# A change to a kernel

A Trainium2 kernel in raw Bass. Each change is traced through the code before it is run; then its result is given, and at the end why.

## The inputs

The reference program's inputs, by name, type and shape:

~~~text
x: float32 [8, 1024, 128]
adj: float32 [1024, 1024]
L0_gnn_W1: float32 [256, 128]
L0_gnn_b1: float32 [256]
L0_gnn_g1: float32 [256]
L0_gnn_be1: float32 [256]
L0_gnn_W2: float32 [128, 256]
L0_gnn_b2: float32 [128]
L0_gnn_g2: float32 [128]
L0_gnn_be2: float32 [128]
L1_gnn_W: float32 [128, 128]
L1_gnn_b_lin: float32 [128]
L1_gnn_b: float32 [128]
L2_gnn_W1: float32 [128, 128]
L2_gnn_b1: float32 [128]
L2_gnn_W2: float32 [128, 128]
L2_gnn_b2: float32 [128]
L3_gnn_W: float32 [128, 128]
L3_gnn_a: float32 [256, 1]
~~~

## The kernel

This version passes the check below. Parts that the changes do not touch are left out, as marked.

~~~python
from contextlib import ExitStack, contextmanager
import concourse.bass as bass
from concourse import mybir
ALU = mybir.AluOpType
ACT = mybir.ActivationFunctionType
F32 = mybir.dt.float32
BF16 = mybir.dt.bfloat16
AX_X = mybir.AxisListType.X
P = 128
N = 1024
NT = N // P
RETIRED = []
# ... lines 13 to 21 left out
def load_adjacency(nc, S, adj, tag="0"):
    with semaphore(nc, "adj_loaded" + tag) as adj_loaded, nc.Block() as block:
# ... lines 24 to 29 left out
def build_constants(nc, S):
    with semaphore(nc, "filled") as filled, semaphore(nc, "selected") as selected, nc.Block() as block:
        @block.gpsimd
        def _(pool):
# ... lines 34 to 36 left out
            nc.gpsimd.affine_select(out=S["ident"][:, :], in_=S["ident"][:, :], compare_op=ALU.not_equal, fill=1.0,
                                    base=0, pattern=[[-1, P]], channel_multiplier=1).then_inc(selected, 1)
# ... lines 39 to 41 left out
def clear_reflectors(nc, S):
    with semaphore(nc, "v_cleared") as v_cleared, nc.Block() as block:
# ... lines 44 to 47 left out
def build_laplacian(nc, S, gcn=False):
    A, L, ident = S["adj"], S["L"], S["ident"]
    with ExitStack() as ctx:
        tag = "g" if gcn else "l"
        sem = lambda n: ctx.enter_context(semaphore(nc, tag + n))
        turned = [ctx.enter_context(nc.psum_tensor(f"{tag}lap_turned{k}", [P, 2, 512], F32)) for k in range(2)]
# ... lines 54 to 60 left out
        chain = sem("lap_chain")
# ... lines 62 to 73 left out
                last = nc.tensor.matmul(drow[:, t // 4, (t % 4) * P:(t % 4) * P + P], S["ones"][:, :], dg[:, t, :],
                                        start=True, stop=True)
# ... lines 76 to 86 left out
            def link(ins):
                n[0] += 1
                ins.then_inc(chain, 1)
                dve.wait_ge(chain, n[0])
# ... lines 91 to 128 left out
NB_P = 16
PADC = 3 * NB_P + 16
XC = N + 3 * NB_P + 1
def tridiagonalise(nc, S):
    A, V, ident, ones = S["L"], S["V"], S["ident"], S["ones"]
    dB, eB, hinv = S["dB"], S["eB"], S["hinv"]
    with ExitStack() as ctx:
        sem = lambda n: ctx.enter_context(semaphore(nc, "tri_" + n))
        sb = lambda n, s, d=F32: ctx.enter_context(nc.sbuf_tensor("tri_" + n, s, d))
# ... lines 138 to 143 left out
        pair = sb("pair", [P, NB_P, 2]); inv = sb("inv", [P, 2])
# ... lines 145 to 161 left out
        step_ranges = [range(numbers[i], numbers[j - 1] + 1) for i, j in zip(starts, starts[1:] + [len(numbers)])]
        panel_done, saved, window_ready, turned, turned_copied, prod_ready, updated, start_ready, low_ready, last_ready = map(
# ... lines 164 to 169 left out
        def chunks(b):
            T = NT - b
            return [(m, c0, min(512, T * P - c0)) for m in range(T) for c0 in range(0, T * P, 512)]
        per_chunks = [len(chunks(bd[0])) if k != last_body else 0 for k, bd in enumerate(bodies)]
        count = [bd[2] for bd in bodies]
# ... lines 175 to 181 left out
        def _(pool):
# ... lines 183 to 189 left out
            nc.gpsimd.affine_select(out=low[:, :], in_=low[:, :], compare_op=ALU.is_gt, fill=0.0, base=0,
                                    pattern=[[-1, P]], channel_multiplier=1).then_inc(low_ready, 1)
            for k, (b, it0, cnt, s0, s1) in enumerate(bodies):
                T = NT - b
# ... lines 194 to 211 left out
        def _(pe):
# ... lines 213 to 217 left out
            for k, (b, it0, cnt, s0, s1) in enumerate(bodies):
                T = NT - b
# ... lines 220 to 279 left out
        def _(act):
            act.wait_ge(low_ready, 7)
            for k, (b, it0, cnt, s0, s1) in enumerate(bodies):
                T = NT - b
                with act.Fori(0, cnt) as it:
# ... lines 285 to 294 left out
                    for s in range(s0, s1):
                        r = s - s0
                        act.wait_ge(norm_ready, r + 1)
                        nc.scalar.activation(mu[:, :], sigma, ACT.Sqrt, bias=tiny[:, :]).then_inc(root_ready, 1)
                        act.wait_ge(s4_ready, r + 1)
                        nc.scalar.activation(sM[:, b:NT], half_M[:, s, 0:T], ACT.Copy, scale=s4[:, s:s + 1]).then_inc(sM_ready, 1)
                        act.wait_ge(xm_ready, r + 1)
                        act.wait_ge(inv_ready, r + 1)
                        nc.scalar.activation(vm[:, b:NT], xm[:, b:NT], ACT.Copy, scale=inv[:, 1:2]).then_inc(vm_ready, 1)
                    act.wait_ge(panel_done, pn + 1)
                    W = s1 - s0
                    j0 = i0 + (s0 - 1)
                    nc.scalar.activation(V[:, b:NT, bass.ds(j0, W)], A[:, b:NT, N + s0:N + s1], ACT.Copy).then_inc(saved, 1)
                    nc.scalar.activation(eB[:, bass.ds(j0, W)], eS[:, s0:s1], ACT.Copy, scale=2.0).then_inc(saved, 1)
                    nc.scalar.activation(hinv[:, bass.ds(j0, W)], tauS[:, s0:s1], ACT.Copy).then_inc(saved, 1)
                    nc.scalar.activation(DS[:, bass.ds(i0 + s0, W)], dS[:, s0:s1], ACT.Copy).then_inc(saved, 1)
                    if k != last_body:
                        act.wait_ge(turned, pn * 2 + 1)
# ... lines 313 to 317 left out
        def _(dve):
            V_ = nc.vector
# ... lines 320 to 330 left out
            for k, (b, it0, cnt, s0, s1) in enumerate(bodies):
                T = NT - b
                act_t = slice(b, NT)
                with dve.Fori(0, cnt) as it:
                    pn = it + panels_before[k]
                    links = 0
                    def mark(ins):
                        nonlocal links
                        links += 1
                        ins.then_inc(chain, 1)
                        return links
                    def after(m):
                        dve.wait_ge(chain, m)
                    dve.wait_ge(window_ready, pn + 1)
                    for s in range(s0, s1):
                        r = s - s0
                        X = xcol(b); H_ = Hw[:, s, 0:T]; z = zS[:, s, 0:T]
                        c3 = lambda a: a[:, b * 2 * NB_P:b * 2 * NB_P + T * 2 * s].rearrange("p (t f s) -> p t f s", f=2, s=s)
                        spread = lambda a: a.rearrange("p (f s) -> p f s", f=2)[:, :, 0:s].unsqueeze(1).broadcast_to([P, T, 2, s])
# ... lines 350 to 354 left out
                        V_.tensor_tensor_reduce(out=x2[:, act_t], in0=X, in1=X, scale=1.0, scalar=0.0, op0=ALU.mult, op1=ALU.add,
                                                accum_out=part[:, 0:1]).then_inc(norm_part, 1)
# ... lines 357 to 362 left out
                        kk = mark(V_.reciprocal(rt[:, :], mu[:, :]))
                        ins = V_.tensor_scalar(f1, pivot(s)[:, 1:2], pivot(s)[:, 1:2], sigma, ALU.mult, ALU.is_lt)
# ... lines 365 to 368 left out
                        else:
                            ins.then_inc(Bn_ready, 1)
                        after(kk)
                        kk = mark(V_.scalar_tensor_tensor(out=S2[:, :], in0=rt[:, :], scalar=sigma, in1=mu[:, :], op0=ALU.mult, op1=ALU.add))
# ... lines 373 to 376 left out
                        kk = mark(V_.scalar_tensor_tensor(out=pair[:, s, :], in0=S2[:, :].broadcast_to([P, 2]), scalar=sg[:, :], in1=pivot(s), op0=ALU.mult, op1=ALU.add))
                        if s:
                            dve.wait_ge(coefs_ready, r + 1 if s0 else r)
                            k_c = mark(V_.tensor_tensor(c3(prodc), v_w(b)[:, :, :, 0:s], spread(coefs), ALU.mult))
                        after(kk)
                        V_.reciprocal(inv[:, :], pair[:, s, :]).then_inc(inv_ready, 1)
                        if s:
                            after(k_b)
                            V_.tensor_tensor(BnS[:, s, 0:T], Cw[:, act_t, s], rowsum[:, act_t], ALU.add).then_inc(Bn_ready, 1)
                            after(k_c)
                            k_c = mark(V_.tensor_reduce(corr[:, act_t], c3(prodc), mybir.AxisListType.XY, ALU.add))
# ... lines 388 to 391 left out
                        k_t = mark(V_.scalar_tensor_tensor(out=gx[:, act_t], in0=X, scalar=inv[:, 0:1], in1=H_, op0=ALU.mult, op1=ALU.add))
                        k_t = turn()
                        after(k_t)
                        if s:
                            k_t = mark(V_.tensor_tensor(tm, trc, corr[:, act_t], ALU.add))
                            after(k_t)
                        dve.wait_ge(s4_ready, r + 1)
                        V_.scalar_tensor_tensor(out=x3[:, act_t], in0=tm, scalar=c4, in1=gx[:, act_t], op0=ALU.mult, op1=ALU.mult,
                                                accum_out=kp[:, 0:1]).then_inc(kappa_part, 1)
                        dve.wait_ge(sM_ready, r + 1)
                        kk = mark(V_.tensor_tensor(qa[:, act_t], tm, sM[:, act_t], ALU.mult))
                        dve.wait_ge(pool_step, 3 * r + 3)
                        V_.scalar_tensor_tensor(out=z, in0=tm, scalar=c4, in1=fB[:, act_t], op0=ALU.mult, op1=ALU.add).then_inc(z_ready, 1)
                        after(kk)
                        kk = mark(V_.tensor_tensor(q[:, act_t], qa[:, act_t], Bc[:, act_t], ALU.add))
                        dve.wait_ge(vm_ready, r + 1)
                        dve.wait_ge(kappa_ready, r + 1)
                        after(kk)
                        V_.scalar_tensor_tensor(out=X, in0=vm[:, act_t], scalar=kappa(s), in1=q[:, act_t], op0=ALU.mult, op1=ALU.subtract).then_inc(x_ready, 1)
                        dve.wait_ge(v_ready, r + 1)
                        dve.wait_ge(c_ready, r + 1)
                        V_.scalar_tensor_tensor(out=wcol(b, s), in0=vcol(b, s), scalar=c_sum, in1=z, op0=ALU.mult, op1=ALU.subtract).then_inc(w_ready, 1)
# ... lines 414 to 416 left out
                    kk = mark(V_.tensor_tensor(eS[:, s0:s1], pair[:, s0:s1, 1], fl[:, s0:s1], ALU.mult))
                    mark(V_.tensor_tensor(dq[:, f0:s1], zS[:, f0:s1, 0], BnS[:, f0:s1, 0], ALU.subtract))
                    if s0 == 0:
                        mark(V_.tensor_tensor(dq[:, 0:1], zS[:, 0, 0:1], Cw[:, b, 0:1], ALU.subtract))
                    kd = mark(V_.tensor_tensor(tauS[:, s0:s1], pair[:, s0:s1, 1], s4[:, s0:s1], ALU.mult))
                    after(kk)
                    kk = mark(V_.tensor_tensor(eS[:, s0:s1], pivots, eS[:, s0:s1], ALU.subtract))
                    after(kd)
                    V_.scalar_tensor_tensor(out=dS[:, s0:s1], in0=kappas, scalar=2.0, in1=dq[:, s0:s1], op0=ALU.mult, op1=ALU.subtract).then_inc(panel_done, 1)
                    if k == last_body:
                        continue
# ... lines 428 to 439 stand in the diff
                        V_.tensor_tensor(a, a, ring[i % 4][:, 0:w], ALU.add).then_inc(updated, 1)
                    dve.wait_ge(saved, pn * 4 + 5)
            b = NT - 1
            L_ = NB_P - 1
            c3 = prodb[:, 0:2 * L_].rearrange("p (f s) -> p f s", f=2)
            dve.wait_ge(rows_ready, L_)
            dve.wait_ge(x_ready, L_)
            dve.wait_ge(w_ready, L_)
            dve.wait_ge(saved, 4 * sum(count) + 1)
            V_.tensor_tensor(c3, v_w(b)[:, 0, :, 0:L_], rows.rearrange("p (f s) -> p f s", f=2)[:, :, 0:L_], ALU.mult).then_inc(last_ready, 1)
# ... lines 450 to 453 left out
            V_.scalar_tensor_tensor(out=part[:, 0:1], in0=A[:, b, XC:XC + 1], scalar=2.0, in1=ident[:, P - 1:P], op0=ALU.mult, op1=ALU.mult)
            dve.wait_ge(last_ready, 3)
            V_.tensor_tensor(DS[:, :].rearrange("p (t m) -> p t m", m=P), DS[:, :].rearrange("p (t m) -> p t m", m=P), ident[:, :].unsqueeze(1).broadcast_to([P, NT, P]),
# ... lines 457 to 468 left out
def norm_relu(nc, S, tag):
    x, h = S["x"], S["h"]
    with ExitStack() as ctx:
        sem = lambda n: ctx.enter_context(semaphore(nc, f"ln{tag}_" + n))
        sb = lambda n, s: ctx.enter_context(nc.sbuf_tensor(f"ln{tag}_" + n, s, F32))
        tot = sb("tot", [P, GR]); mean = sb("mean", [P, GR]); ss = sb("ss", [P, GR]); var = sb("var", [P, GR])
        root = sb("root", [P, GR]); inv = sb("inv", [P, GR]); sq = sb("sq", [P, 2, NT, D])
        chain, centred, squared, summed, var_ready, root_ready = map(
            sem, ("chain", "centred", "squared", "summed", "var_ready", "root_ready"))
        block = ctx.enter_context(nc.Block())
        bc = lambda a, k=D: a.unsqueeze(2).broadcast_to([P, a.shape[1], k])
# ... lines 480 to 489 left out
        def _(dve):
            V = nc.vector
            n = [0]
            def link(ins):
                n[0] += 1
                ins.then_inc(chain, 1)
                dve.wait_ge(chain, n[0])
            link(V.reduce_sum(tot[:, :], x[:, :, :], axis=AX_X))
            link(V.tensor_scalar(mean[:, :], tot[:, :], 1.0 / D, None, ALU.mult))
            def square_sum(b):
                dve.wait_ge(squared, b + 1)
                V.reduce_sum(ss[:, b * NT:(b + 1) * NT], sq[:, b % 2, :, :], axis=AX_X).then_inc(summed, 1)
            for b in range(NB):
                g = slice(b * NT, (b + 1) * NT)
                V.tensor_tensor(h[:, g, :], x[:, g, :], bc(mean[:, g]), ALU.subtract).then_inc(centred, 1)
# ... lines 505 to 519 left out
def load_rows(nc, S, x):
    with semaphore(nc, "x_loaded") as x_loaded, nc.Block() as block:
# ... lines 522 to 526 left out
def store_rows(nc, S, out):
    with semaphore(nc, "out_stored") as out_stored, nc.Block() as block:
# ... lines 529 to 533 left out
def gcn_layer(nc, S, prm):
    x, h, aT = S["x"], S["h"], S["aT"]
    F2, CH, NC = 2, 512, 2 * NB
    with ExitStack() as ctx:
        sem = lambda n: ctx.enter_context(semaphore(nc, "gcn_" + n))
        sb = lambda n, s: ctx.enter_context(nc.sbuf_tensor("gcn_" + n, s, F32))
# ... lines 540 to 547 left out
        (loaded, w_turned, w_ready, hb_ready, agg_done, agg_copied, z_done, z_copied, z_stat, chain, var_ready, root_ready,
         aff_ready, relu_done, o_done, o_copied, y_done, t_done, t_added) = map(sem, (
# ... lines 550 to 562 left out
        def _(pool):
            pool.sem_inc(agg_done, 2)
            with pool.Fori(0, NB) as b:
                pool.wait_ge(agg_done, 2 * b + 2)
                nc.gpsimd.tensor_copy(hb[:, :, :], h[:, bass.ds(b * NT, NT), :]).then_inc(hb_ready, 1)
# ... lines 568 to 571 left out
                nc.tensor.transpose(psT[0][:, f, :], w1[:, f, :], S["ident"][:, :]).then_inc(w_turned, 1)
                nc.tensor.transpose(psT[0][:, 2 + f, :], w2[:, f * P:(f + 1) * P], S["ident"][:, :]).then_inc(w_turned, 1)
# ... lines 574 to 598 left out
                    last = nc.tensor.transpose(psT[i % 2][:, s, :], z[:, 0, i * CH + s * P:i * CH + (s + 1) * P], S["ident"][:, :])
# ... lines 600 to 604 left out
        def _(act):
# ... lines 606 to 608 left out
            with act.Fori(0, NB) as b:
# ... lines 610 to 613 left out
                for c in range(2):
                    for f in range(F2):
                        act.wait_ge(z_done, 4 * b + (2 * c + f + 5))
                        nc.scalar.activation(z[:, f, bass.ds(b * N + c * CH, CH)], psZ[2 * c + f][:, :], ACT.Identity,
                                             bias=vec[:, 0, f:f + 1]).then_inc(z_copied, 1)
# ... lines 619 to 638 left out
            def link(ins):
                n[0] += 1
                ins.then_inc(chain, 1)
                dve.wait_ge(chain, n[0])
# ... lines 643 to 678 left out
def attention_layer(nc, S, prm, dot):
    x, h, adj, ident = S["x"], S["h"], S["adj"], S["ident"]
    tag = "dot_" if dot else "gat_"
    T = NT
    with ExitStack() as ctx:
        sem = lambda n: ctx.enter_context(semaphore(nc, tag + n))
        sb = lambda n, s: ctx.enter_context(nc.sbuf_tensor(tag + n, s, F32))
# ... lines 686 to 807 left out
        def _(dve):
# ... lines 809 to 813 left out
                V.tensor_scalar(rep[:, :], S["ones"][:, :], cols[:, 1:2], None, ALU.mult).then_inc(rep_ready, 1)
                V.tensor_scalar(adj[:, :, :], adj[:, :, :], 0.0, -1e30, ALU.is_equal, ALU.mult).then_inc(chain, 1)
            dve.wait_ge(chain, 1)
            LINKS = 4 * T if dot else 4 * T
            with dve.Fori(0, NB) as b:
                k = [1]
                def link(ins):
                    k[0] += 1
                    ins.then_inc(chain, 1)
                    dve.wait_ge(chain, b * LINKS + k[0])
# ... lines 824 to 831 left out
                def process(t):
# ... lines 833 to 842 left out
                    else:
# ... lines 844 to 848 left out
                        V.tensor_tensor_reduce(out=st, in0=m[:, :], in1=adj[:, t, :], scale=1.0, scalar=-3e38, op0=ALU.add, op1=ALU.max,
                                               accum_out=mx[:, t:t + 1]).then_inc(z_read, 1)
# ... lines 851 to 867 left out
def spectral_layer(nc, S, prm):
    x, h, U, UT = S["x"], S["h"], S["U"], S["UT"]
    with ExitStack() as ctx:
        sem = lambda n: ctx.enter_context(semaphore(nc, "spec_" + n))
        sb = lambda n, s: ctx.enter_context(nc.sbuf_tensor("spec_" + n, s, F32))
# ... lines 873 to 947 left out
def turn_matrix(nc, S, src, dst, tag):
    with ExitStack() as ctx:
# ... lines 950 to 959 left out
                    last = nc.tensor.transpose(pst[t % 4][:, s // 4, (s % 4) * P:(s % 4 + 1) * P], src[:, s, t * P:(t + 1) * P], S["ident"][:, :])
                last.then_inc(done, 1)
        @block.scalar
        def _(act):
            for t in range(0, NT, 2):
                act.wait_ge(done, t + 1)
                nc.scalar.activation(dst[:, t, :], flat(pst[t % 4][:, :, :]), ACT.Copy).then_inc(copied[0], 1)
# ... lines 967 to 971 left out
def back_transform(nc, S):
    V_, U = S["V"], S["U"]
    with ExitStack() as ctx:
        sem = lambda n: ctx.enter_context(semaphore(nc, "bt_" + n))
        sb = lambda n, s: ctx.enter_context(nc.sbuf_tensor("bt_" + n, s, F32))
# ... lines 977 to 981 left out
        rooted, scaled, gram_done, tri_ready, chain, mm, cp, vt_done, vt_copied, c_done, c_copied, u_done, u_sub, sel = (sem(k) for k in names)
        ident = S["ident"]
# ... lines 984 to 1032 left out
        def _(pool):
            for b in range(NT):
                nc.gpsimd.tensor_copy(one[:, b, :], ident[:, :]).then_inc(sel, 1)
            pool.wait_ge(chain, 1)
            nc.gpsimd.affine_select(out=lowP[:, 0, :, :], in_=inv[:, 1, :, :], compare_op=ALU.is_gt, fill=0.0, base=0,
                                    pattern=[[0, NT], [-1, P]], channel_multiplier=1).then_inc(tri_ready, 1)
            nc.gpsimd.affine_select(out=upN[:, 0, :, :], in_=inv[:, 1, :, :], compare_op=ALU.is_gt, fill=0.0, base=0,
                                    pattern=[[0, NT], [1, P]], channel_multiplier=-1).then_inc(tri_ready, 1)
        @block.scalar
        def _(act):
            nc.scalar.activation(root[:, :], S["hinv"][:, :], ACT.Sqrt).then_inc(rooted, 1)
            for i, b in enumerate(reversed(range(NT))):
                act.wait_ge(vt_done, i + 1)
                nc.scalar.activation(vT[:, i % 2, b * P:N], flat(psG[0][:, :, :])[:, b * P:N], ACT.Copy).then_inc(vt_copied, 1)
        @block.vector
        def _(dve):
# ... lines 1049 to 1052 left out
            V.reciprocal(c1[:, :], c1[:, :]).then_inc(rooted, 1)
# ... lines 1054 to 1060 left out
            V.tensor_tensor(V_[:, :, :], V_[:, :, :], root[:, :].unsqueeze(1).broadcast_to([P, NT, N]), ALU.mult).then_inc(scaled, 1)
# ... lines 1062 to 1065 left out
            V.tensor_tensor(inv[:, 0, :, :], one[:, :, :], lowP[:, 0, :, :], ALU.subtract).then_inc(tri_ready, 1)
# ... lines 1067 to 1071 left out
                V.tensor_copy(upN[:, 1 - a, :, :], v3(psG[1])).then_inc(cp, 1)
                dve.wait_ge(mm, 2 * r + 2)
                V.tensor_copy(inv[:, 1 - a, :, :], v3(psG[2])).then_inc(cp, 1)
            n = 0
            for i, b in enumerate(reversed(range(NT))):
                dve.wait_ge(c_done, 2 * i + 1)
                V.tensor_copy(c1[:, :], flat(psG[1][:, :, :])).then_inc(c_copied, 1)
                dve.wait_ge(c_done, 2 * i + 2)
                V.tensor_copy(c2[:, :], flat(psG[1][:, :, :])).then_inc(c_copied, 1)
                for k, t in enumerate(range(b, NT)):
                    n += 1
# ... lines 1083 to 1169 stand in the diff
            link(V.memset(ne2p[:, :], 0.0))
            link(V.scalar_tensor_tensor(out=ne2p[:, 1:N], in0=nep[:, 1:N], scalar=-1.0, in1=nep[:, 1:N], op0=ALU.mult, op1=ALU.mult))
            link(V.tensor_copy(dH[0:HP, :], dB[0:HP, 0:M]))
            link(V.tensor_copy(dH[HP:P, ::-1], dB[HP:P, M:N]))
            link(V.tensor_copy(ne2H[0:HP, :], ne2p[0:HP, 0:M]))
# ... lines 1175 to 1181 stand in the diff
            link(V.tensor_tensor(a2[:, :], a1[:, 0:N], a1[:, 1:N + 1], ALU.add))
            link(V.tensor_tensor(a1[:, 0:N], dB[:, :], a2[:, :], ALU.add))
            link(V.tensor_reduce(bd[:, 0:1], a1[:, 0:N], AX_X, ALU.max))
            link(V.tensor_tensor(a1[:, 0:N], dB[:, :], a2[:, :], ALU.subtract))
# ... lines 1186 to 1233 stand in the diff
                link(V.scalar_tensor_tensor(out=u[:, :], in0=mid[:, 0, :], scalar=ne2p[:, M:M + 1], in1=seq[:, 0, 0, :], op0=ALU.mult, op1=ALU.mult))
                link(V.tensor_tensor(mid[:, 3, :], mid[:, 1, :], mid[:, 2, :], ALU.mult))
                V.tensor_tensor(mid[:, 3, :], mid[:, 3, :], u[:, :], ALU.add).then_inc(middle_ready, 1)
                dve.wait_ge(signs_ready, q + 1)
# ... lines 1238 to 1252 stand in the diff
    dB, nep, ne2p, lam, Y = S["dB"], S["nep"], S["ne2p"], S["lam"], S["Y"]
    with ExitStack() as ctx:
        sem = lambda n: ctx.enter_context(semaphore(nc, "vec_" + n))
        sb = lambda n, s, d=F32: ctx.enter_context(nc.sbuf_tensor("vec_" + n, s, d))
        rF = S["rF"]; rB = S["rB"]
        q = sb("q", [P, 4, NT]); g1 = sb("g1", [P, N]); g2 = sb("g2", [P, N]); C = sb("C", [P, N + 1]); b = sb("b", [P, N]); f = sb("f", [P, N])
        mn = sb("mn", [P, NT]); nn = sb("nn", [P, NT]); gk = sb("gk", [P, NT]); t8 = sb("t8", [P, NT]); root = sb("root", [P, NT])
        UN = 32
        fixed = lambda i: f[:, i * UN * NT:(i + 1) * UN * NT].rearrange("p (s t) -> p s t", t=NT)
        dF, dT, pF, pT = (fixed(i) for i in range(4)); eF = sb("eF", [P, UN]); eT = sb("eT", [P, UN])
        chain, norm_ready, root_ready = map(sem, ("chain", "norm_ready", "root_ready"))
# ... lines 1264 to 1273 left out
        def _(dve):
            n = [0]
            def link(ins):
                n[0] += 1
                ins.then_inc(chain, 1)
                dve.wait_ge(chain, n[0])
# ... lines 1280 to 1283 left out
            for rnd in range(2):
                link(V.memset(pF[:, UN - 1, :], 0.0)); link(V.memset(pT[:, 0, :], 0.0))
                for t in range(NT):
                    link(V.tensor_scalar(Y[:, t, :], dB[:, :], lam[:, t:t + 1], None, ALU.subtract))
                with dve.Fori(0, N // UN) as it:
                    i0 = it * UN
                    j0 = it * (-UN) + (N - UN)
                    k = 0
                    def step(ins):
                        nonlocal k
                        k += 1
                        ins.then_inc(chain, 1)
                        dve.wait_ge(chain, it * (6 * UN + 6) + (n[0] + k - 1))
                    rows = lambda arr, i: arr[:, :, bass.ds(i, UN)].rearrange("p t s -> p s t")
                    step(V.tensor_copy(dF[:, :, :], rows(Y, i0)))
                    step(V.tensor_copy(eF[:, :], ne2p[:, bass.ds(i0, UN)]))
                    step(V.tensor_copy(dT[:, :, :], rows(Y, j0)))
# ... lines 1301 to 1419 left out
def program(nc, x, adj, prm, out):
    RETIRED.clear()
    with ExitStack() as ctx:
        sb = lambda n, s, d=F32: ctx.enter_context(nc.sbuf_tensor(n, s, d))
        mat = lambda n, k=N: nc.sbuf_tensor(n, [P, NT, k], F32)
        S = {"ident": sb("ident", [P, P]), "ident16": sb("ident16", [P, P], BF16), "ones": sb("ones", [P, P]), "deg": sb("deg", [P, NT]),
             "x": sb("x", [P, GR, D])}
# ... lines 1427 to 1500 left out
~~~

## The check

Each version is built for the chip and then run in the instruction-level simulator with its race detector on. The run must end, and the outputs must be finite and agree with the reference within bounds. A version can fail by a data race, a semaphore race, a deadlock, NaN or inf, wrong values, a read of memory that it has not written, or a refusal by the build. The simulator fills memory that was never written with NaN and refuses most reads of bytes that still belong to an earlier tile.

## Change 1, to the kernel above

~~~diff
--- before.py
+++ after.py
@@ -428,12 +428,12 @@
                     after(kk)
                     dve.wait_ge(x_ready, s1 - s0)
                     dve.wait_ge(turned, pn * 2 + 2)
-                    for numbers_ in step_ranges:
-                        dve.sem_clear(numbers_)
                     for h in range((T + 3) // 4):
                         w = min(4, T - 4 * h) * P
                         last = V_.tensor_copy(PTb[:, (b + 4 * h) * P:(b + 4 * h) * P + w], ring[2 + h][0:2 * NB_P, 0:w])
                     last.then_inc(turned_copied, 1)
+                    for numbers_ in step_ranges:
+                        dve.sem_clear(numbers_)
                     for i, (m, c0, w) in enumerate(chunks(b)):
                         dve.wait_ge(prod_ready, it * per_chunks[k] + (chunks_before[k] + i + 1))
                         a = A[:, b + m, b * P + c0:b * P + c0 + w]
@@ -1083,87 +1083,120 @@
                     dve.wait_ge(u_done, n)
                     V.tensor_tensor(U[:, t, :], U[:, t, :], flat(psG[2 + k % 2][:, :, :]), ALU.subtract).then_inc(u_sub, 1)
             dve.wait_ge(u_sub, n)
-PASSES = 7
+REFINE = 3
 PTS = 7
 GRP = 8
+PACK = 8
 KEEP = 1e-20
+I32 = mybir.dt.int32
 def eigenvalues(nc, S):
     dB, eB, nep, ne2p, lam, ident = S["dB"], S["eB"], S["nep"], S["ne2p"], S["lam"], S["ident"]
     HP = P // 2
     M = N // 2
     B = 2 * NT
     W = B * PTS
+    HW = W // 2
     NG = M // GRP
+    GRID = HP * W
+    ROWS = 4
+    FILLS = HP // ROWS
+    NPASS = REFINE + 1
     with ExitStack() as ctx:
         sem = lambda n: ctx.enter_context(semaphore(nc, "ev_" + n))
         sb = lambda n, s, d=F32: ctx.enter_context(nc.sbuf_tensor("ev_" + n, s, d))
-        a1 = sb("a1", [P, N + 1]); a2 = sb("a2", [P, N]); bd = sb("bound", [P, 4]); width = sb("width", [P, PASSES + 1])
-        frac = sb("frac", [P, B, PTS]); kth = sb("kth", [P, B]); x = sb("x", [P, B, PTS]); lo = sb("lo", [P, B])
+        a1 = sb("a1", [P, N + 1]); a2 = sb("a2", [P, N]); bd = sb("bound", [P, 4]); width = sb("width", [P, NPASS + 1])
+        frac = sb("frac", [P, B, PTS]); grid = sb("grid", [P, W]); kth = sb("kth", [P, B]); kth8 = sb("kth8", [P, NT]); kbias = sb("kbias", [P, NT])
+        x = sb("x", [P, B, PTS]); lo = sb("lo", [P, B]); base = sb("base", [P, 1])
         dH = sb("dH", [P, M]); ne2H = sb("ne2H", [P, M])
-        dG = sb("dG", [P, 8 * GRP]); ne2G = sb("ne2G", [P, 8 * GRP])
-        seq = sb("seq", [P, 2, GRP + 2, W]); sgn = sb("sgn", [P, 2, GRP + 1, W]); prod = sb("prod", [P, GRP, W]); acc = sb("acc", [P, GRP, W])
-        u = sb("u", [P, W]); mx = sb("mx", [P, W]); same = sb("same", [P, W]); ge = sb("ge", [P, B, PTS]); nb = sb("nb", [P, B])
-        swap = sb("swap", [P, P]); fold = sb("fold", [P, P]); top = sb("top", [P, 1]); bottom = sb("bottom", [P, 1])
+        dG = sb("dG", [P, PACK * GRP]); ne2G = sb("ne2G", [P, PACK * GRP])
+        seq = sb("seq", [P, 2, GRP + 2, W]); sgn = sb("sgn", [P, 2, GRP + 1, W], BF16); prod = sb("prod", [P, 2, GRP, W], BF16)
+        u = sb("u", [P, W]); mx = sb("mx", [P, W]); um = sb("um", [P, W], BF16); none = sb("none", [P, GRP // 2 * W], BF16)
+        Sg = sb("Sg", [P, W]); ge = sb("ge", [P, B, PTS]); nb = sb("nb", [P, B])
+        swap = sb("swap", [P, P]); fold16 = sb("fold16", [P, P], BF16); top = sb("top", [P, 1]); bottom = sb("bottom", [P, 1])
         mid = sb("mid", [P, 4, W]); ms = sb("mid_sign", [P, 4, W])
+        below = sb("below", [P, NT, FILLS]); idx = sb("idx", [P, NT]); idx2 = sb("idx2", [P, NT]); flat1 = sb("flat1", [P, ROWS * W]); junkV = sb("junkV", [P, ROWS * W]); junkA = sb("junkA", [P, ROWS * W])
         other = ctx.enter_context(nc.psum_tensor("ev_other", [P, 512], F32))[:, 0:2 * W].rearrange("p (s w) -> p s w", s=2)
-        total = ctx.enter_context(nc.psum_tensor("ev_total", [P, 512], F32))[:, 0:W]
+        agree = ctx.enter_context(nc.psum_tensor("ev_agree", [P, 512], F32))[:, 0:GRP // 2 * W]
+        turned = ctx.enter_context(nc.psum_tensor("ev_turned", [P, 512], F32))[:, 0:NT]
+        spread = [ctx.enter_context(nc.psum_tensor(f"ev_spread{k}", [P, 512], F32))[:, 0:ROWS * W] for k in range(4)]
         dummy = sb("dummy", [P, 2])
-        chain, tables, sgn_done, sgn_free, counted, cleared, swapped, middle_ready, signs_ready, folded, halves_counted = map(
-            sem, ("chain", "tables", "sgn_done", "sgn_free", "counted", "cleared", "swapped", "middle_ready", "signs_ready",
-                  "folded", "halves_counted"))
+        setup, chain, tables, seq_ready, sgn_done, prod_ready, counted, ends_ready, swapped, middle_ready, signs_ready, halves_ready, folded, grid_ready, \
+            spread_ready, evens, odds, idx_ready, idx_swapped, row_done = map(
+                sem, ("setup", "chain", "tables", "seq_ready", "sgn_done", "prod_ready", "counted", "ends_ready", "swapped", "middle_ready", "signs_ready",
+                      "halves_ready", "folded", "grid_ready", "spread_ready", "evens", "odds", "idx_ready", "idx_swapped", "row_done"))
         block = ctx.enter_context(nc.Block())
-        LINKS = 2 * GRP + 4
-        HEAD, TAIL = 31, 15
-        PACK = 8
-        first = [HEAD + q * (NG // PACK * (PACK * LINKS + 2) + TAIL) for q in range(PASSES)]
+        halves = (slice(0, HW), slice(HW, W))
         @block.gpsimd
         def _(pool):
-            nc.gpsimd.memset(dummy[:, 0:1], 0.0).then_inc(sgn_free, 2)
             nc.gpsimd.iota(frac[:, :, :], pattern=[[0, B], [1, PTS]], base=1, channel_multiplier=0,
                            allow_small_or_imprecise_dtypes=True).then_inc(tables, 1)
             nc.gpsimd.iota(kth[:, :], pattern=[[P, B]], base=-N, channel_multiplier=2,
                            allow_small_or_imprecise_dtypes=True).then_inc(tables, 1)
-            for q in range(PASSES):
-                if q:
-                    pool.wait_ge(cleared, q)
-                base = q * (1 + 2 * NG)
-                nc.gpsimd.memset(acc[:, :, :], 0.0).then_inc(counted, 1)
-                with pool.Fori(0, NG // 2) as pair:
-                    g = pair * 2
-                    for z in range(2):
-                        pool.wait_ge(sgn_done, g + (q * NG + z + 2))
-                        pool.wait_ge(counted, 2 * g + (base + 2 * z + 1))
-                        nc.gpsimd.tensor_tensor(prod[:, :, :], sgn[:, z, 0:GRP, :], sgn[:, z, 1:GRP + 1, :], ALU.mult).then_inc(counted, 1)
-                        pool.wait_ge(counted, 2 * g + (base + 2 * z + 2))
-                        nc.gpsimd.tensor_tensor(acc[:, :, :], acc[:, :, :], prod[:, :, :], ALU.add).then_inc(counted, 1)
-                        nc.gpsimd.memset(dummy[:, 0:1], 0.0).then_inc(sgn_free, 1)
+            nc.gpsimd.iota(kth8[:, :], pattern=[[2 * P, NT]], base=-N, channel_multiplier=2,
+                           allow_small_or_imprecise_dtypes=True).then_inc(tables, 1)
+            nc.gpsimd.iota(grid[:, :], pattern=[[1, W]], base=1, channel_multiplier=W,
+                           allow_small_or_imprecise_dtypes=True).then_inc(tables, 1)
+            nc.gpsimd.memset(none[:, :], 0.0).then_inc(tables, 1)
+            nc.gpsimd.memset(flat1[:, :], 1.0).then_inc(tables, 1)
         @block.scalar
         def _(act):
-            nc.scalar.activation(dummy[:, 1:2], S["ones"][:, 0:1], ACT.Copy).then_inc(sgn_done, 1)
-            for q in range(PASSES):
+            nc.scalar.activation(dummy[:, 1:2], S["ones"][:, 0:1], ACT.Sign).then_inc(sgn_done, 1)
+            for q in range(NPASS):
                 with act.Fori(0, NG // PACK) as it:
-                    g = it * PACK
                     for y in range(PACK):
-                        z = y % 2
-                        act.wait_ge(chain, it * (PACK * LINKS + 2) + (first[q] + 2 + y * LINKS + 2 * GRP))
-                        act.wait_ge(sgn_free, g + (q * NG + y + 1))
-                        nc.scalar.activation(sgn[:, z, :, :], seq[:, z, 1:GRP + 2, :], ACT.Sign).then_inc(sgn_done, 1)
+                        g = it * PACK + (q * NG + y)
+                        act.wait_ge(seq_ready, g + 1)
+                        act.wait_ge(prod_ready, it * PACK + (q * (NG + 1) + y + 1))
+                        nc.scalar.activation(sgn[:, y % 2, :, :], seq[:, y % 2, 1:GRP + 2, :], ACT.Sign).then_inc(sgn_done, 1)
                 act.wait_ge(middle_ready, q + 1)
                 nc.scalar.activation(ms[:, :, :], mid[:, :, :], ACT.Sign).then_inc(signs_ready, 1)
+                if q == 0:
+                    act.wait_ge(grid_ready, 1)
+                    for c in range(1, FILLS, 2):
+                        act.wait_ge(spread_ready, c + 1)
+                        for t in range(NT):
+                            nc.scalar.activation(junkA[:, :], spread[c % 4], ACT.Sign, bias=kbias[:, t:t + 1], scale=-1.0, accum_out=below[:, t, c:c + 1]).then_inc(row_done, 1)
+                            act.wait_ge(row_done, c // 2 * NT + t + 1)
+                        nc.scalar.copy(dummy[:, 1:2], kbias[:, 0:1]).then_inc(odds, 1)
         @block.tensor
         def _(pe):
-            for q in range(PASSES):
-                pe.wait_ge(chain, first[q] + (NG // PACK) * (PACK * LINKS + 2))
+            pe.wait_ge(tables, 6)
+            for q in range(NPASS):
+                def count(z):
+                    for h in range(2):
+                        last = nc.tensor.matmul(agree, fold16[:, :], prod[:, z, h * (GRP // 2):(h + 1) * (GRP // 2), :].rearrange("p s w -> p (s w)"),
+                                                start=False, stop=False, skip_group_check=True)
+                    last.then_inc(counted, 1)
+                pe.wait_ge(prod_ready, q * (NG + 1) + 2)
+                nc.tensor.matmul(agree, fold16[:, :], none[:, :], start=True, stop=False, skip_group_check=True)
+                with pe.Fori(0, NG // PACK) as it:
+                    for y in range(PACK):
+                        pe.wait_ge(prod_ready, it * PACK + (q * (NG + 1) + y + 2))
+                        count(y % 2)
+                pe.wait_ge(prod_ready, (q + 1) * (NG + 1) + 1)
+                count(NG % 2)
+                pe.wait_ge(ends_ready, q + 1)
                 nc.tensor.matmul(other, swap[:, :], seq[:, 0, 0:2, :], start=True, stop=True).then_inc(swapped, 1)
-                pe.wait_ge(halves_counted, q + 1)
-                nc.tensor.matmul(total, fold[:, :], same[:, :], start=True, stop=True).then_inc(folded, 1)
+                pe.wait_ge(halves_ready, q + 1)
+                nc.tensor.matmul(agree[:, 0:W], fold16[:, :], um[:, :], start=False, stop=True, skip_group_check=True).then_inc(folded, 1)
+                if q == 0:
+                    pe.wait_ge(grid_ready, 1)
+                    for c in range(FILLS):
+                        if c >= 4:
+                            pe.wait_ge(odds if c % 2 else evens, (c - 4) // 2 + 1)
+                        for r in range(ROWS):
+                            i = c * ROWS + r
+                            last = nc.tensor.matmul(spread[c % 4][:, r * W:(r + 1) * W], ident[:, i:i + 1].broadcast_to([P, P]), Sg[:, :], start=True, stop=True)
+                        last.then_inc(spread_ready, 1)
+                    pe.wait_ge(idx_ready, 1)
+                    nc.tensor.matmul(turned, swap[:, :], idx[:, :], start=True, stop=True).then_inc(idx_swapped, 1)
         @block.vector
         def _(dve):
             n = [0]
             def link(ins):
                 n[0] += 1
-                ins.then_inc(chain, 1)
-                dve.wait_ge(chain, n[0])
+                ins.then_inc(setup, 1)
+                dve.wait_ge(setup, n[0])
             V = nc.vector
             link(V.memset(nep[:, :], 0.0))
             link(V.tensor_scalar(nep[:, 1:N], eB[:, 0:N - 1], -1.0, None, ALU.mult))
@@ -1175,7 +1208,7 @@
             link(V.tensor_copy(ne2H[HP:P, ::-1], ne2p[HP:P, M + 1:N + 1]))
             link(V.tensor_copy(swap[:, 0:HP], ident[:, HP:P]))
             link(V.tensor_copy(swap[:, HP:P], ident[:, 0:HP]))
-            link(V.tensor_tensor(fold[:, :], ident[:, :], swap[:, :], ALU.add))
+            link(V.tensor_tensor(fold16[:, :], ident[:, :], swap[:, :], ALU.add))
             link(V.reduce_sum(top[:, :], ident[:, 0:HP], axis=AX_X))
             link(V.tensor_scalar(bottom[:, :], top[:, :], -1.0, None, ALU.add))
             link(V.scalar_tensor_tensor(out=a1[:, :], in0=nep[:, :], scalar=-1.0, in1=nep[:, :], op0=ALU.mult, op1=ALU.max))
@@ -1186,48 +1219,76 @@
             link(V.tensor_reduce(bd[:, 1:2], a1[:, 0:N], AX_X, ALU.min))
             link(V.tensor_tensor(bd[:, 2:3], bd[:, 0:1], bd[:, 1:2], ALU.subtract))
             link(V.tensor_scalar(bd[:, 3:4], bd[:, 2:3], 1e-3, 1e-6, ALU.mult, ALU.add))
-            link(V.tensor_tensor(bd[:, 1:2], bd[:, 1:2], bd[:, 3:4], ALU.subtract))
+            link(V.tensor_tensor(base[:, :], bd[:, 1:2], bd[:, 3:4], ALU.subtract))
             link(V.scalar_tensor_tensor(out=width[:, 0:1], in0=bd[:, 3:4], scalar=2.0, in1=bd[:, 2:3], op0=ALU.mult, op1=ALU.add))
-            dve.wait_ge(tables, 2)
+            dve.wait_ge(tables, 6)
             link(V.scalar_tensor_tensor(out=kth[:, :], in0=bottom[:, :].broadcast_to([P, B]), scalar=float(P), in1=kth[:, :],
                                         op0=ALU.mult, op1=ALU.add))
-            link(V.memset(lo[:, :], 0.0))
-            link(V.tensor_scalar(lo[:, :], lo[:, :], bd[:, 1:2], None, ALU.add))
-            assert n[0] == HEAD - 5, n
-            for q in range(PASSES):
-                link(V.tensor_scalar(width[:, q + 1:q + 2], width[:, q:q + 1], 1.0 / (PTS + 1), None, ALU.mult))
-                link(V.tensor_scalar(x[:, :, :], frac[:, :, :], width[:, q + 1:q + 2], None, ALU.mult))
-                link(V.tensor_tensor(x[:, :, :], x[:, :, :], lo[:, :].unsqueeze(2).broadcast_to([P, B, PTS]), ALU.add))
-                xw = x[:, :, :].rearrange("p t m -> p (t m)")
+            link(V.scalar_tensor_tensor(out=grid[:, :], in0=bottom[:, :].broadcast_to([P, W]), scalar=float(GRID), in1=grid[:, :],
+                                        op0=ALU.mult, op1=ALU.add))
+            link(V.tensor_scalar(kbias[:, :], kth8[:, :], 0.5, None, ALU.add))
+            V.memset(prod[:, :, :, :], 0.0).then_inc(prod_ready, 1)
+            V.memset(um[:, :], 0.0).then_inc(counted, 2)
+            xw = x[:, :, :].rearrange("p t m -> p (t m)")
+            for q in range(NPASS):
+                if q == 0:
+                    link(V.tensor_scalar(width[:, 1:2], width[:, 0:1], 1.0 / (GRID + 1), None, ALU.mult))
+                    link(V.tensor_scalar(xw, grid[:, :], width[:, 1:2], base[:, :], ALU.mult, ALU.add))
+                else:
+                    link(V.tensor_scalar(width[:, q + 1:q + 2], width[:, q:q + 1], 1.0 / (PTS + 1), None, ALU.mult))
+                    link(V.tensor_scalar(x[:, :, :], frac[:, :, :], width[:, q + 1:q + 2], None, ALU.mult))
+                    link(V.tensor_tensor(x[:, :, :], x[:, :, :], lo[:, :].unsqueeze(2).broadcast_to([P, B, PTS]), ALU.add))
                 link(V.memset(seq[:, 0, 0, :], 0.0))
                 link(V.memset(seq[:, 0, 1, :], 1.0))
-                assert n[0] == first[q], (n, first)
+                link(V.memset(sgn[:, 1, :, :], 0.0))
                 with dve.Fori(0, NG // PACK) as it:
-                    g = it * PACK
                     k = 0
-                    def step(ins):
+                    def mark(ins):
                         nonlocal k
                         k += 1
                         ins.then_inc(chain, 1)
-                        dve.wait_ge(chain, it * (PACK * LINKS + 2) + (n[0] + k))
-                    step(V.tensor_copy(dG[:, :], dH[:, bass.ds(it * (PACK * GRP), PACK * GRP)]))
-                    step(V.tensor_copy(ne2G[:, :], ne2H[:, bass.ds(it * (PACK * GRP), PACK * GRP)]))
+                        return k
+                    def after(m):
+                        dve.wait_ge(chain, m)
+                    mark(V.tensor_copy(dG[:, :], dH[:, bass.ds(it * (PACK * GRP), PACK * GRP)]))
+                    kk = mark(V.tensor_copy(ne2G[:, :], ne2H[:, bass.ds(it * (PACK * GRP), PACK * GRP)]))
+                    ready = [kk, kk]
                     for y in range(PACK):
                         z = y % 2
                         for s in range(GRP):
                             i = y * GRP + s
-                            step(V.scalar_tensor_tensor(out=u[:, :], in0=xw, scalar=dG[:, i:i + 1], in1=seq[:, z, s + 1, :],
-                                                        op0=ALU.subtract, op1=ALU.mult))
-                            step(V.scalar_tensor_tensor(out=seq[:, z, s + 2, :], in0=seq[:, z, s, :], scalar=ne2G[:, i:i + 1], in1=u[:, :],
-                                                        op0=ALU.mult, op1=ALU.add))
-                        step(V.tensor_reduce(mx[:, :], seq[:, z, GRP:GRP + 2, :].rearrange("p s w -> p w s"), AX_X, ALU.max,
-                                             apply_absolute_value=True))
-                        step(V.tensor_scalar(mx[:, :], mx[:, :], 1e-36, None, ALU.max))
-                        step(V.reciprocal(mx[:, :], mx[:, :]))
-                        dve.wait_ge(sgn_done, g + (q * NG + y + 1))
-                        step(V.tensor_tensor(seq[:, 1 - z, 0:2, :], seq[:, z, GRP:GRP + 2, :],
-                                             mx[:, :].unsqueeze(1).broadcast_to([P, 2, W]), ALU.mult))
-                n[0] += (NG // PACK) * (PACK * LINKS + 2)
+                            ku = [0, 0]
+                            for c, h in enumerate(halves):
+                                after(ready[c])
+                                ku[c] = mark(V.scalar_tensor_tensor(out=u[:, h], in0=xw[:, h], scalar=dG[:, i:i + 1], in1=seq[:, z, s + 1, h],
+                                                                    op0=ALU.subtract, op1=ALU.mult))
+                            for c, h in enumerate(halves):
+                                after(ku[c])
+                                ins = V.scalar_tensor_tensor(out=seq[:, z, s + 2, h], in0=seq[:, z, s, h], scalar=ne2G[:, i:i + 1], in1=u[:, h],
+                                                             op0=ALU.mult, op1=ALU.add)
+                                ready[c] = mark(ins)
+                            if s == 3:
+                                dve.wait_ge(sgn_done, it * PACK + (q * NG + y + 1))
+                                dve.wait_ge(counted, it * PACK + (q * (NG + 1) + y + 1))
+                                V.tensor_tensor(prod[:, z, :, :], sgn[:, 1 - z, 0:GRP, :], sgn[:, 1 - z, 1:GRP + 1, :], ALU.mult).then_inc(prod_ready, 1)
+                        kr = [0, 0]
+                        for c, h in enumerate(halves):
+                            after(ready[c])
+                            ins = V.tensor_reduce(mx[:, h], seq[:, z, GRP:GRP + 2, h].rearrange("p s w -> p w s"), AX_X, ALU.max, apply_absolute_value=True)
+                            kr[c] = mark(ins)
+                        V.memset(dummy[:, 0:1], 0.0).then_inc(seq_ready, 1)
+                        for c, h in enumerate(halves):
+                            after(kr[c])
+                            kr[c] = mark(V.tensor_scalar(mx[:, h].bitcast(I32), mx[:, h].bitcast(I32), 0x7F800000, 0x7F000000, ALU.bitwise_and, ALU.bitwise_xor))
+                        for c, h in enumerate(halves):
+                            after(kr[c])
+                            ready[c] = mark(V.tensor_tensor(seq[:, 1 - z, 0:2, h], seq[:, z, GRP:GRP + 2, h], mx[:, h].unsqueeze(1).broadcast_to([P, 2, HW]), ALU.mult))
+                    after(max(ready))
+                    dve.sem_clear(range(chain.num, chain.num + 1))
+                dve.wait_ge(sgn_done, (q + 1) * NG + 1)
+                V.memset(dummy[:, 0:1], 0.0).then_inc(ends_ready, 1)
+                dve.wait_ge(counted, (q + 1) * (NG + 1))
+                V.tensor_tensor(prod[:, NG % 2, :, :], sgn[:, 1, 0:GRP, :], sgn[:, 1, 1:GRP + 1, :], ALU.mult).then_inc(prod_ready, 1)
                 dve.wait_ge(swapped, q + 1)
                 link(V.tensor_copy(mid[:, 0:2, :], other))
                 link(V.tensor_copy(mid[:, 2, :], seq[:, 0, 1, :]))
@@ -1238,15 +1299,34 @@
                 link(V.tensor_tensor(u[:, :], ms[:, 3, :], ms[:, 2, :], ALU.mult))
                 link(V.tensor_tensor(u[:, :], u[:, :], ms[:, 1, :], ALU.subtract))
                 link(V.tensor_tensor(u[:, :], u[:, :], ms[:, 0, :], ALU.mult))
-                dve.wait_ge(counted, (q + 1) * (1 + 2 * NG))
-                V.tensor_reduce(same[:, :], acc[:, :, :].rearrange("p s w -> p w s"), AX_X, ALU.add).then_inc(cleared, 1)
-                dve.wait_ge(cleared, q + 1)
-                V.scalar_tensor_tensor(out=same[:, :], in0=u[:, :], scalar=top[:, :], in1=same[:, :], op0=ALU.mult, op1=ALU.add).then_inc(halves_counted, 1)
+                V.tensor_scalar(um[:, :], u[:, :], top[:, :], None, ALU.mult).then_inc(halves_ready, 1)
                 dve.wait_ge(folded, q + 1)
-                link(V.tensor_tensor(ge[:, :, :], total.rearrange("p (b m) -> p b m", b=B), kth[:, :].unsqueeze(2).broadcast_to([P, B, PTS]), ALU.is_le))
-                link(V.reduce_sum(nb[:, :], ge[:, :, :], axis=AX_X))
-                link(V.scalar_tensor_tensor(out=lo[:, :], in0=nb[:, :], scalar=width[:, q + 1:q + 2], in1=lo[:, :], op0=ALU.mult, op1=ALU.add))
-            link(V.tensor_scalar(width[:, 0:1], width[:, PASSES:PASSES + 1], 0.5, None, ALU.mult))
+                total = V.tensor_reduce(Sg[:, :], agree.rearrange("p (s w) -> p w s", w=W), AX_X, ALU.add)
+                if q:
+                    link(total)
+                    link(V.tensor_tensor(ge[:, :, :], Sg[:, :].rearrange("p (b m) -> p b m", b=B), kth[:, :].unsqueeze(2).broadcast_to([P, B, PTS]), ALU.is_le))
+                    link(V.reduce_sum(nb[:, :], ge[:, :, :], axis=AX_X))
+                    link(V.scalar_tensor_tensor(out=lo[:, :], in0=nb[:, :], scalar=width[:, q + 1:q + 2], in1=lo[:, :], op0=ALU.mult, op1=ALU.add))
+                    continue
+                total.then_inc(grid_ready, 1)
+                for c in range(0, FILLS, 2):
+                    dve.wait_ge(spread_ready, c + 1)
+                    for t in range(NT):
+                        link(V.scalar_tensor_tensor(out=junkV[:, :], in0=spread[c % 4], scalar=kth8[:, t:t + 1], in1=flat1[:, :], op0=ALU.is_le, op1=ALU.mult,
+                                                    accum_out=below[:, t, c:c + 1]))
+                    V.memset(dummy[:, 0:1], 0.0).then_inc(evens, 1)
+                dve.wait_ge(odds, FILLS // 2)
+                link(V.reduce_sum(idx[:, :], below[:, :, 0:FILLS:2], axis=AX_X))
+                link(V.reduce_sum(idx2[:, :], below[:, :, 1:FILLS:2], axis=AX_X))
+                link(V.tensor_scalar(idx2[:, :], idx2[:, :], float(ROWS * W * FILLS // 2), 0.5, ALU.add, ALU.mult))
+                V.tensor_tensor(idx[:, :], idx[:, :], idx2[:, :], ALU.add).then_inc(idx_ready, 1)
+                dve.wait_ge(idx_swapped, 1)
+                dve.wait_ge(idx_ready, 1)
+                for rows_, even, odd in ((slice(0, HP), idx, turned), (slice(HP, P), turned, idx)):
+                    V.tensor_copy(lo[rows_, 0:B:2], even[rows_, :])
+                    link(V.tensor_copy(lo[rows_, 1:B:2], odd[rows_, :]))
+                link(V.tensor_scalar(lo[:, :], lo[:, :], width[:, 1:2], base[:, :], ALU.mult, ALU.add))
+            link(V.tensor_scalar(width[:, 0:1], width[:, NPASS:NPASS + 1], 0.5, None, ALU.mult))
             link(V.tensor_scalar(lam[0:HP, :], lo[0:HP, 0:B:2], width[0:HP, 0:1], None, ALU.add))
             link(V.tensor_scalar(lam[HP:P, :], lo[HP:P, 1:B:2], width[HP:P, 0:1], None, ALU.add))
 def eigenvectors(nc, S):
~~~

### Trace

1. The diff in order.
 - Tridiagonalise: the `dve.sem_clear(numbers_)` loop moves below the `PTb` copies and their `turned_copied` increment.
 - Eigenvalues, set-up: 7 passes become `NPASS = 4`. With W=112, HW=56, NG=64, FILLS=16, GRID=7168, the first pass uses a shared grid. `sgn`, `prod`, `um`, `none`, `fold16` become or start as BF16. PSUM tensors are `other`, `agree`, `turned` and four `spread`. There are 20 semaphores.
 - Pool: counting removed; six table fills instead.
 - ACT: new waits on `seq_ready` and `prod_ready`, and odd spread fills.
 - PE: counting by matmul into `agree`, then spreads and a swap of `idx`.
 - DVE: set-up through `setup`, halved recurrence through a cleared `chain`, products, even spread fills, new `lo`.

2. The moved clear. Could an increment for the next panel land before it? The earlier waits, `x_ready` at s1-s0 and `turned` at pn*2+2, still stand ahead of it. What newly precedes it is only the `PTb` copies and `turned_copied`. The printed work that follows, waiting on `prod_ready` and adding with `then_inc(updated, 1)`, comes after the clear in DVE order. DVE's own next step begins at `window_ready`. What gates ACT, Pool and PE at the next panel's start is in lines left out, so a dependence on `turned_copied` alone cannot be excluded, and no printed line shows one.

3. Space. `sgn` falls from 8064 to 4032 bytes and `prod` stays at 3584; `acc` (3584) goes. `flat1`, `junkV`, `junkA` add 5376 and `none` 896; `grid`, `below` and `um` add 448, 512 and 224. Net growth is near zero. PSUM is seven 2 KiB tensors, within eight banks.

4. `prod_ready`. The initial memset gives 1; each pass gives 64 in the loop and 1 after it, so 65. PE begins pass q at 65q+2, the first product, and group g waits 65q+g+2. For q=0, g=0 that is 2; g=31 is 33; g=63 is 65; the closing `count(NG % 2)` waits 66. Each equals the product it reads, with slot `y % 2` matching `prod[:, z]`.

5. `counted`. It starts at 2 and grows 65 a pass. DVE group g waits 65q+g+1. The slot's last reader, group g-2, brings it to 2+65q+g-1, the same value. The closing product waits 65q+65, which is group 62's count on slot 0. Suspicion: group 0 of pass 1 waits only 66, while the closing count of pass 0 on slot 0 brings 67. The previous `dve.wait_ge(folded, q + 1)` lies between; `folded` is on a later matmul, and by the Trainium skill's TensorE page matmuls start and complete in program order. The reader has finished.

6. Signs. ACT group g writes `sgn[:, y % 2]` after `prod_ready` 65q+g+1, the product of group g-1, which read signs of g-2 in that slot. DVE's product waits `sgn_done` 64q+g+1, which counts the dummy and signs through g-1. At g=0 it reads `sgn[:, 1]`, zeroed by `link(V.memset(sgn[:, 1, :, :], 0.0))`, so the first product adds nothing. Group 1 overwrites that slot only after 65q+2.

7. `seq`. Does the `dummy` memset signal before the rows exist? Each reduce is preceded by `after(ready[c])`, so both halves' writes have completed when the memset is issued. Rescaling writes `seq[:, 1 - z, 0:2]`, which ACT read for group g-1; the `sgn_done` wait at s == 3 covers that read.

8. Halves and `chain`. `u[:, h]` is written after `ready[c]`, its former reader's mark, and read after `ku[c]`. `dG` and `ne2G` are rewritten only after the whole iteration. `ready` ends with the last two marks, so `after(max(ready))` sees every increment before `sem_clear`. ACT no longer waits on `chain`, and PE does not either. No increment crosses the clear.

9. Rescaling by bits. AND with 0x7F800000 leaves the exponent e; XOR gives e^254, so 254-e for even e and 256-e for odd. The product lies in [1,2) or [4,8): a positive factor, so signs hold. Zero gives a 2^127 factor and stays zero. Only e=1 gives infinity, a magnitude near 2^-126 after a rescaled group, which is remote. The Trainium skill says bitwise operands pass as raw bits.

10. `agree`. The `none` matmul has `start=True` over all 448 columns, setting the bits; later ones have `start=False` and add. BF16 operands are only 0, ±1 and ±2, exact. The `um` matmul adds into columns 0:112, and the reduce over four slots yields the old total. The next pass restarts the bank only after a DVE product issued behind the completed reduce (linked, or through `grid_ready` and the spreads for q=0).

11. Pass ends. `ends_ready` comes before DVE's wait for 65q+65; PE's loop alone reaches 65q+66. PE then takes the last product, `ends_ready`, `swapped`, `halves_ready`, `folded`. No cycle appears.

12. Spreads. Stationary `ident[:, i:i + 1].broadcast_to([P, P])` yields row i of `Sg` on every partition. Fill 4 waits `evens` 1, fill 5 `odds` 1, fill 15 `odds` 6, which is fill 11 released: right slot. ACT and DVE use different banks. ACT's sums are 2*count-448; adding 3584 over eight fills and halving restores the count. `kbias` has +0.5, so `Sign` never meets zero on integers. `flat1` is behind `tables` 6, and that total matches six Pool fills.

13. `lo`. `kth8` is index 128t+p; `turned` brings the other half's index. Rows 0:64 get even from `idx` and odd from `turned`, rows 64:128 the reverse, agreeing with `kth` on both halves. The first copy of each pair has no increment, but the linked second follows it on a strict-FIFO engine. Then lo = base + idx*width, consistent with a grid starting at 1. Final resolution divides by 7169*512, finer than 8^7.

14. Weighing. No printed count, slot or value fails. The riskiest new access is rewriting `prod[:, 0]` at a pass start, closed by `dve.wait_ge(folded, q + 1)`. What remains is the moved clear, whose outside waits are unseen, and the legality of the step-0 stationary operand. A pass is forecast; if it fails, a semaphore race at the moved clear would be the likeliest form.

Verdict before the run: it passes the check (chance of passing: 77 in 100).

### Result

The version passed the check. It also gave the right result on a Trainium2 chip.

## Why change 1 passed

A near version failed with a semaphore race:

~~~text
SemaphoreRace: DVE (I-25411) increments semaphore 151:ev_compared from 2 to 3 and is not ordered after PE (I-24373)'s wait for it >= 2, which can be met by Activation (I-24002) (incremented it to 2) and also by this update: on hardware the wait may pass after either.
~~~

From that version to this one:

~~~diff
--- before.py
+++ after.py
@@ -1122,7 +1122,7 @@
         dummy = sb("dummy", [P, 2])
         setup, chain, tables, seq_ready, sgn_done, prod_ready, counted, ends_ready, swapped, middle_ready, signs_ready, halves_ready, folded, grid_ready, \
-            spread_ready, compared, idx_ready, idx_swapped, row_done = map(
+            spread_ready, evens, odds, idx_ready, idx_swapped, row_done = map(
                 sem, ("setup", "chain", "tables", "seq_ready", "sgn_done", "prod_ready", "counted", "ends_ready", "swapped", "middle_ready", "signs_ready",
-                      "halves_ready", "folded", "grid_ready", "spread_ready", "compared", "idx_ready", "idx_swapped", "row_done"))
+                      "halves_ready", "folded", "grid_ready", "spread_ready", "evens", "odds", "idx_ready", "idx_swapped", "row_done"))
         block = ctx.enter_context(nc.Block())
         halves = (slice(0, HW), slice(HW, W))
@@ -1158,5 +1158,5 @@
                             nc.scalar.activation(junkA[:, :], spread[c % 4], ACT.Sign, bias=kbias[:, t:t + 1], scale=-1.0, accum_out=below[:, t, c:c + 1]).then_inc(row_done, 1)
                             act.wait_ge(row_done, c // 2 * NT + t + 1)
-                        nc.scalar.copy(dummy[:, 1:2], kbias[:, 0:1]).then_inc(compared, 1)
+                        nc.scalar.copy(dummy[:, 1:2], kbias[:, 0:1]).then_inc(odds, 1)
         @block.tensor
         def _(pe):
@@ -1184,5 +1184,5 @@
                     for c in range(FILLS):
                         if c >= 4:
-                            pe.wait_ge(compared, c - 3 + (c - 3) % 2)
+                            pe.wait_ge(odds if c % 2 else evens, (c - 4) // 2 + 1)
                         for r in range(ROWS):
                             i = c * ROWS + r
@@ -1315,6 +1315,6 @@
                         link(V.scalar_tensor_tensor(out=junkV[:, :], in0=spread[c % 4], scalar=kth8[:, t:t + 1], in1=flat1[:, :], op0=ALU.is_le, op1=ALU.mult,
                                                     accum_out=below[:, t, c:c + 1]))
-                    V.memset(dummy[:, 0:1], 0.0).then_inc(compared, 1)
-                dve.wait_ge(compared, FILLS)
+                    V.memset(dummy[:, 0:1], 0.0).then_inc(evens, 1)
+                dve.wait_ge(odds, FILLS // 2)
                 link(V.reduce_sum(idx[:, :], below[:, :, 0:FILLS:2], axis=AX_X))
                 link(V.reduce_sum(idx2[:, :], below[:, :, 1:FILLS:2], axis=AX_X))
~~~

The likeliest break was the reuse of the four `spread` banks. DVE reads even fills and ACT odd ones, independently, and PE refills a bank four fills later. The line that keeps this right is `pe.wait_ge(odds if c % 2 else evens, (c - 4) // 2 + 1)`: each semaphore has one incrementing engine, so fill 5 waits for ACT's release of fill 1, and fill 15 waits `odds` 6, the release of fill 11.

In the near version both engines incremented `compared`, and PE waited `c - 3 + (c - 3) % 2`, which is 2 for both c=4 and c=5. Fills 0 to 3 need no release, so DVE can finish fills 0 and 2 and bring the count to 2 while ACT still reads bank 1. The message shows this: PE's wait for 2 was met by ACT's increment, and DVE's increment from 2 to 3 is not ordered after it. That increment is likely fill 2's release; the message names the ids but not the source lines. The rule behind the message: an increment that a wait did not count, but that could meet it in place of one it counted, must be ordered after the wait or after the increments that the wait counted. An early pass would let PE write a bank still being read, which the Trainium skill's PSUM page calls a collision; that was not run on a chip.

The trace in hindsight. The forecast was right. Step 12 decided it: fills 4, 5 and 15 wait `evens` 1, `odds` 1 and `odds` 6, each the release of the same bank, and the recount agrees. It did not say why two semaphores are needed, and step 14 named `prod[:, 0]` as the riskiest access instead. The counts in steps 4 and 5 (65 a pass, `counted` starting at 2) also hold. Step 2 rested on left-out lines for what gates the next panel. The pass settles that doubt for the simulator, and the chip result shows the right values; the same runs settle that the broadcast stationary operand is accepted.

To carry over. When two engines release alternate buffers to a third, check whether one shared count can be reached by the wrong engine's releases; a semaphore per releasing engine ties each wait to the buffer it frees.
